# A change to a kernel

A Trainium2 kernel in raw Bass. Each change is traced through the code before it is run; then its result is given, and at the end why.

## The inputs

The reference program's inputs, by name, type and shape:

~~~text
x: float32 [4, 512, 512]
ctx_2048: float32 [4, 1024, 512]
g_xattn: float32 [1]
g_ffn: float32 [1]
L0_xattn_wq: float32 [512, 512]
L0_xattn_bq: float32 [512]
L0_xattn_wkv: float32 [1024, 512]
L0_xattn_bkv: float32 [1024]
L0_xattn_wp: float32 [512, 512]
L0_xattn_bp: float32 [512]
L0_ffn_gate_w: float32 [512, 1536]
L0_ffn_up_w: float32 [512, 1536]
L0_ffn_down_w: float32 [1536, 512]
L0_ffn_gate_scale: float32 [1536]
L0_ffn_up_scale: float32 [1536]
L0_ffn_down_scale: float32 [512]
~~~

## The kernel

This version passes the check below. Parts that the changes do not touch are left out, as marked.

~~~python
from contextlib import ExitStack
import numpy as np
import concourse.bass as bass
from concourse import mybir
ALU = mybir.AluOpType
ACT = mybir.ActivationFunctionType
AX = mybir.AxisListType
F32 = mybir.dt.float32
F16 = mybir.dt.float16
BF16 = mybir.dt.bfloat16
U16 = mybir.dt.uint16
P = 128
B, N, C = 4, 512, 512
M = 1024
H, DH = 16, 32
F = 1536
HG = P // DH
G = H // HG
CT, NT, MT, FT = C // P, N // P, M // P, F // P
SCALE = 1.0 / float(np.sqrt(DH))
EPS = 1e-5
ROUND = 1.5 * 2.0 ** 23
CMAX = 60000.0
FREE_RING, HEAD_RING = (0, 1, 2, 3), (0, 4, 5, 1, 2, 3)
O_BANK, DEN_BANK, PAIR = 4, 5, 6
DIFF, DIFF0 = 4, 2
# ... lines 27 to 37 stand in the diff
              + [f"PROJ{t}" for t in range(NT)] + [f"X2T{c}" for c in range(CT)])
CHAIN = (["V0"] + CHAIN_LAST[0:5] + ["V1", "V2", "V3"] + CHAIN_LAST[5:9] + ["V4"] + CHAIN_LAST[9:13]
         + ["V5", "V6", "V7"] + TURNED + CHAIN_LAST[13:])
PARTS = 2 * NT
# ... lines 42 to 49 stand in the diff
SINGLES = len(DIFFS) - _first
UNIT_MIDS0.update({SINGLES + 2: [("W", 0, 0)], SINGLES + 3: [("W", 1, 0)]})
UNIT_STEPS0[1] = UNIT_STEPS0[1] + [("K", 2, 0)]
UNIT_STEPS0[7] = UNIT_STEPS0[7] + [("K", 3, 0)]
UNIT_LIST0 = [s for u in range(G * MT) for s in UNIT_MIDS0.get(u, []) + UNIT_STEPS0[u]]
def slot(n):
    g, i = divmod(n, PARTS)
    turned = [("S", g - 1, 0)] if i == 1 and g else []
    halved = [("K", 0, 0)] if n == 0 else [("K", g + 1, 0)] if i == 1 and g < G - 1 else []
    before = [("R",) + DIFFS[n - 1][1:]] if n else []
    return turned + before + halved + DIFFS[n:n + 1] if n else halved + DIFFS[:1]
DOWN_AT = {"DOWN0": (2, 6, 10), "DOWN1": (2, 6, 10), "DOWN2": (2, 6), "DOWN3": (1, 8)}
DOWN_AT_LATE = {"DOWN0": (1, 4, 7, 10)}
def beside_products(gates, downs):
    places = [f"K{n}" for n in range(2, 8)] + [f"GU{k}" for k in gates] + [n for n in downs for _ in downs[n]]
    assert len(places) == len(DIFFS) + 2
    steps = {}
    for n, name in enumerate(places):
        steps.setdefault(name, []).append(slot(n) if n <= len(DIFFS) else [("S", G - 1, 0)])
# ... lines 69 to 73 left out
def ffn_seq(b):
    seq = []
    for name in GU_SEQ + (DOWN_SEQ[:1] if b == B - 2 else DOWN_SEQ):
        tops = [f"TOP{s[1]}" for part in AHEAD[b].get(name, []) for s in part if s[0] == "S"]
# ... lines 78 to 88 left out
D_BANK = [{n: k % 8 if k < len(CHAIN) else FREE_RING[(k - len(CHAIN)) % 4] for k, n in enumerate(seq)}
          for seq in D_SEQ[:B - 1]]
_banks = (0, 1, 2, 3, 4, 5, 7, 0, 1, 2, 3, 4, 6, 5, 7, 0)
D_BANK.append({n: _banks[k] if k < len(_banks) else (k + 1) % 8 for k, n in enumerate(D_SEQ[B - 1])})
AHEAD_UNITS = ((11, 13, 15, 17, 19) + tuple(range(SINGLES, SINGLES + 8)), (3,) + tuple(range(8, 25)))
AHEAD_EARLY = (2, 2)
STREAM0 = [s for n in A_SEQ0 for part in STEPS0.get(n, []) for s in part] + UNIT_LIST0
assert [s for s in STREAM0 if s[0] == "D"] == DIFFS
STREAM0 = [s for s in STREAM0 if s[0] in "RSW"]
STREAM = [("R",) + s[1:] for s in DIFFS]
# ... lines 99 to 107 left out
assert _frees == B * len(DIFFS)
UNITS = G * MT
P_RING = (2, 3)
ADDED = (tuple(range(MT - 1)),) * G
ADD_HEADS = 2
ADD_PARTS = HG // ADD_HEADS
ADD_UNITS = [g * MT + t for g in range(G) for t in ADDED[g][1:]]
CTX_CHUNK = 128
CHUNKS = M // CTX_CHUNK
CHUNKS_BY_GATES = ((1, 2, 4, 5, 7, 8, 10, 11),) * 2
# ... lines 118 to 124 stand in the diff
WP_UNITS, WP_ROWS = (0, 1, 3, 4, 6, 7, 9), (6, 9)
W_VARIANCE = 16
W_ALL = 28
# ... lines 128 to 130 left out
assert W_EARLY + sum(W_UNITS) + W_LATE == W_STEPS
W_AHEAD = {"keys1": 5, "shift0": 8, "queries1": 10, "shift1": 13, "stack2": 15, "shift2": 17, "stack3": 19,
           "shift3": 23, "residual": 30}
W_STACK = {2: (15, 15, 15, 15, 15, 16), 3: (19, 19, 19, 20, 20, 22)}
DOWN_FREE = 6
# ... lines 136 to 150 stand in the diff
def hi_count(b, name):
    return b * len(HI_SEQ) + (HI_SEQ0 if b == 0 else HI_SEQ).index(name) + 1
def by_dve(name):
    return name[:2] not in ("OQ", "GU", "SX", "XT")
# ... lines 155 to 167 left out
def copies_count(b, name):
    return b * X_COPIES + TURNED.index(name) + 1
# ... lines 170 to 173 left out
def added(b, u):
    return b > 0 and u % MT in ADDED[u // MT]
def add_count(b, u, j):
    at = u + 1 if u % MT == 0 else u
# ... lines 178 to 197 left out
class Steps:
    def __init__(self, eng, sem):
        self.eng, self.sem, self.n = eng, sem, 0
    def mark(self, ins):
        ins.then_inc(self.sem, 1)
        self.n += 1
        return self.n
    def wait(self, n):
        self.eng.wait_ge(self.sem, n)
def build(nc, ctxT, x, wq, wkvT, wp, gate_w, up_w, down_w, bqT, bkT, bv, bp, gsT, usT, ds,
          g_x, g_f, out):
    with ExitStack() as ctx:
        def sb(name, shape, dt=F32):
            return ctx.enter_context(nc.sbuf_tensor(name, shape, dt))
        def sem(name):
            return ctx.enter_context(nc.semaphore(name))
        ps = ctx.enter_context(nc.psum_tensor("ps", [P, 8, 512], F32))
# ... lines 215 to 237 left out
        sw_q = sb("sw_q", [P, CT])
        sw_p = sb("sw_p", [P, CT])
        small = sb("small", [P, 64])
# ... lines 241 to 256 left out
        xs = sb("xs", [P, NT, C])
        xq = sb("xq", [P, NT, C], BF16)
# ... lines 259 to 274 left out
        x2T = xs[:, :, :].rearrange("p t n -> p (t n)").bitcast(F16).rearrange("p (s c n) -> p s c n", s=2, c=CT)
        tmp = qst[:, 1, :, :].rearrange("p j n -> p (j n)").bitcast(F32).rearrange("p (s n) -> p s n", s=2)
        fus = xq[:, :, :].rearrange("p t n -> p (t n)").bitcast(F32).rearrange("p (s n) -> p s n", s=2)
# ... lines 278 to 281 left out
        bv_rows = r1[0:DH + 1, 3, 0:C // 2].bitcast(F16)
        ones = r1[0:DH + 1, 3, C // 2:C // 2 + P // 2].bitcast(F16)
        sx_bc = r1[:, 0, :]
# ... lines 285 to 289 left out
        xqT = r1[:, 8:10, :].rearrange("p a n -> p (a n)").bitcast(BF16).rearrange("p (c n) -> p c n", c=CT)
# ... lines 291 to 295 left out
        wst = w_up[:, :, :].rearrange("p c f -> p (c f)").bitcast(F32)[:, 0:CT * C].rearrange("p (t c) -> p t c", t=CT)
        wrows = w_down[:, 0:CT, :].bitcast(BF16)
        wdiag = w_down[:, CT:CT + 2, :].rearrange("p a n -> p (a n)").bitcast(F32)
        wkst = vv[:, :, :].rearrange("p (c a) n -> p c (a n)", c=CT)
        cst = r1[:, 0:8, :].rearrange("p (c a) n -> p c (a n)", c=CT)
# ... lines 301 to 308 stand in the diff
            sem("pool_setup"), sem("dve_setup"), sem("act_setup"), sem("pe_setup"), sem("split_hi"), sem("pre_step"))
        w_loaded = [sem("w_loaded0"), sem("w_loaded1"), sem("w_loaded2"), sem("w_loaded3")]
        rows_set = sem("rows_set")
        bv_set, v_out = sem("bv_set"), sem("v_out")
        w_mask, w_magnitude, w_done, w_step = sem("w_mask"), sem("w_magnitude"), sem("w_done"), sem("w_step")
        ctx_in = [sem("ctx_in0"), sem("ctx_in1"), sem("ctx_in2")]
        ctx_hi_done, ctx_ready = sem("ctx_hi_done"), sem("ctx_ready")
        xs_in, xn_ready, x_in, x_biased, stored, x_done = (
            sem("xs_in"), sem("xn_ready"), sem("x_in"), sem("x_biased"), sem("stored"), sem("x_done"))
        a_full, a_free, a_hi, qt_ready = sem("a_full"), sem("a_free"), sem("a_hi"), sem("qt_ready")
        dve_step, var_ready, rstd_ready = sem("dve_step"), sem("var_ready"), sem("rstd_ready")
        xq_ready, diag_ready, oy_ready, oq_ready, oqt_copied, x2_ready = (
            sem("xq_ready"), sem("diag_ready"), sem("oy_ready"), sem("oq_ready"), sem("oqt_copied"), sem("x2_ready"))
        stack_in = [sem("stack_in0"), sem("stack_in1")]
        m_full, m_free, crow_ready = sem("m_full"), sem("m_free"), sem("crow_ready")
        kdiff_ready, diff_full, diff_kept = sem("kdiff_ready"), sem("diff_full"), sem("diff_kept")
        s_full, exp_done, p_used = sem("s_full"), sem("exp_done"), sem("p_used")
        p_dve, acc_read = sem("p_dve"), sem("acc_read")
        o_full, o_out, den_out = sem("o_full"), sem("o_out"), sem("den_out")
        d_full, d_free, x2_hi, silu_done, fu_ready, f_hi, f_ready = (
            sem("d_full"), sem("d_free"), sem("x2_hi"), sem("silu_done"), sem("fu_ready"),
            sem("f_hi"), sem("f_ready"))
        def bank(n, rows=P, dt=F32):
            v = ps[0:rows, n, :]
            return v if dt == F32 else v.bitcast(dt)
        def kept(b, n):
            return kept0[n % 2] if b == 0 else kept1[:, 2 * (n % 2):2 * (n % 2) + 2, :]
        def f2_at(b, part, i):
            if b < B - 2:
                return f2[:, part, i, :]
            k, n = divmod(part * FT + i, 2 * CT)
# ... lines 340 to 345 stand in the diff
            return x_last[:, t, :] if b == B - 1 else xres[:, t, :]
        def crow_rows(g):
            return crow[g // 2 * DH:g // 2 * DH + HG, g % 2, :]
# ... lines 349 to 355 left out
        def down_steps(tiles):
            rows = down_w.rearrange("(c p) f -> p c f", p=P)
            for c in tiles:
# ... lines 359 to 364 left out
        assert len(w_steps) == W_STEPS
        block = ctx.enter_context(nc.Block())
        @block.sync
# ... lines 368 to 380 stand in the diff
                             (bv_bc[:, :], bv.partition_broadcast(P)), (bp_bc[:, :], bp.partition_broadcast(P)),
                             (ds_bc[:, :], ds.partition_broadcast(P))):
                sp.dma_start(dst, src).then_inc(consts_in, 16)
# ... lines 384 to 396 left out
            sp.wait_ge(rows_ready, CT)
            sp.dma_start(wst, wp.rearrange("(t p) c -> p t c", p=P)).then_inc(wp_in, 16)
            def stack(dst_of, sources, g, upto=(0, 0, 0)):
                for dst4, src in enumerate(sources):
# ... lines 401 to 421 left out
            def load_x(b):
                sp.dma_start(xs[:, :, :], x[b].rearrange("(t p) c -> p t c", p=P)).then_inc(xs_in, 16)
# ... lines 424 to 426 left out
            sp.wait_ge(a_free, a_free_count("K1"))
            stack(kst, (khi, khi, klo), 0)
            sp.wait_ge(a_free, a_free_count("Q0"))
            stack(qst, (qhi, qlo, qhi), 0)
            load_weights(W_AHEAD["keys1"])
            sp.wait_ge(a_free, a_free_count("K3"))
# ... lines 433 to 437 left out
            sp.wait_ge(a_free, a_free_count("Q1"))
# ... lines 439 to 441 left out
            for b in range(B):
                for g in range(2, G):
                    if b == 0:
                        load_weights(W_AHEAD[f"stack{g}"])
                    sp.wait_ge(s_full, exp_count(b, (g - 1) * MT - 1, HG - 1))
# ... lines 447 to 457 left out
                if b < B - 1:
                    sp.wait_ge(d_free, d_free_count(b, "Q0"))
# ... lines 460 to 488 left out
        def _(pool):
            nc.gpsimd.memset(identf[:, :], 0.0).then_inc(pool_setup, 1)
            nc.gpsimd.memset(esel[:, :, :], 0.0).then_inc(pool_setup, 1)
            nc.gpsimd.memset(zero[:, :], 0.0).then_inc(pool_setup, 1)
            pool.wait_ge(pool_setup, 1)
            nc.gpsimd.affine_select(out=identf[:, :], in_=identf[:, :], compare_op=ALU.not_equal, fill=1.0,
                                    base=0, pattern=[[-1, P]], channel_multiplier=1).then_inc(pool_setup, 1)
            nc.gpsimd.memset(onesf[:, :], 1.0).then_inc(pool_setup, 1)
            nc.gpsimd.memset(mhalf[:, :], -0.5).then_inc(pool_setup, 1)
            pool.wait_ge(pool_setup, 4)
            nc.gpsimd.tensor_copy(identb[:, :], identf[:, :]).then_inc(pool_setup, 1)
# ... lines 500 to 504 left out
            def split_ctx(b, c):
# ... lines 506 to 508 left out
                cols = slice(c * CTX_CHUNK, (c + 1) * CTX_CHUNK)
# ... lines 510 to 516 left out
            def inverse_deviation(n, tiles=slice(0, NT)):
                pool.wait_ge(var_ready, n)
                nc.gpsimd.tensor_tensor(rstd[:, tiles], mv[:, tiles, 1], mhalf[:, tiles], ALU.pow).then_inc(rstd_ready, 1)
            nc.gpsimd.memset(minus[:, :], -1.0).then_inc(rows_set, 1)
            pool.wait_ge(pool_setup, 7)
            for g in range(G):
                nc.gpsimd.memset(esel[:, g, g:g + 1], 1.0).then_inc(rows_set, 1)
            def round_weights(k):
                w, mag = w_in[W_BUFFER[k]], w_mag[W_BUFFER[k]]
                pool.wait_ge(w_magnitude, k + 1)
                nc.gpsimd.tensor_tensor(w, w, mag, ALU.add).then_inc(w_step, 1)
# ... lines 528 to 539 stand in the diff
            nc.gpsimd.memset(bv_rows[:, :], 0.0).then_inc(bv_set, 1)
            pool.wait_ge(consts_in, 5 * 16)
            for n, row in enumerate((0, DH)):
                pool.wait_ge(bv_set, 2 + n)
                nc.gpsimd.tensor_tensor(bv_rows[row:row + 1, :], bv_bc[row:row + 1, :],
                                        zero[row:row + 1, 0:1].broadcast_to([1, C]), ALU.add).then_inc(bv_set, 1)
# ... lines 546 to 557 left out
            def first_units():
                for k in range(W_STEPS - W_LATE):
                    if k == W_EARLY:
                        pool.wait_ge(a_full, a_count(f"V{MT - 1}"))
                        load_ctx(1, 0)
                    if k == w_at["up", 0, 0]:
                        pool.wait_ge(rows_ready, 2 * CT)
# ... lines 565 to 575 left out
            for b in range(B):
# ... lines 577 to 585 left out
                else:
                    for h in range(2):
                        inverse_deviation(variance_of_x2(b) + h, slice(2 * h, 2 * h + 2))
                if b == 0:
                    for k in range(W_STEPS - W_LATE + W_CHAIN, W_STEPS):
# ... lines 591 to 604 left out
                for c in range(len(CHUNKS_BY_GATES[b]) if ahead else CHUNKS, CHUNKS):
                    chunk(b + 2, c)
        @block.scalar
        def _(act):
# ... lines 609 to 619 stand in the diff
                for t in tiles:
                    act.wait_ge(dve_setup, base + 6 + 2 * (t + 1))
                    nc.scalar.activation(wrows[:, t, :], wst[:, t, :], ACT.Copy, bias=-ROUND).then_inc(rows_ready, 1)
            def x_turned(full, count_of, bank_of):
                act.wait_ge(full, count_of("SX"))
                nc.scalar.copy(sx_bc, bank(bank_of("SX"))).then_inc(x_copied, 1)
                for c in range(CT):
                    act.wait_ge(full, count_of(f"XT{c}"))
                    nc.scalar.copy(xqT[:, c, :], bank(bank_of(f"XT{c}"), dt=BF16)[:, 0:N]).then_inc(x_copied, 1)
            def q_half(n, ct):
                act.wait_ge(qt_ready, n * CT + ct + 1)
                nc.scalar.activation(qhi[:, ct, :], qt[:, ct % 2, :], ACT.Identity,
                                     bias=bq_c[:, ct:ct + 1]).then_inc(a_hi, 1)
            def k_half(full, count, bank_no, n):
                ct, half = divmod(n, 2)
                act.wait_ge(full, count)
                nc.scalar.activation(khi[:, ct, half * 512:(half + 1) * 512], bank(bank_no),
                                     ACT.Identity, bias=bk_c[:, ct:ct + 1]).then_inc(a_hi, 1)
            def first_k_halves(names):
# ... lines 639 to 650 stand in the diff
                    "p (c n) -> p c n", c=2)).then_inc(wq_turned, 1)
# ... lines 652 to 659 stand in the diff
                for s in steps:
                    if s[0] != "D":
                        continue
                    n, first_bank = DIFFS.index(s), diff_bank(b, s)
                    act.wait_ge(diff_full, diff_count(b, s))
                    if n >= 2:
                        act.wait_ge(m_free, FREE_AFTER[b, ("R",) + DIFFS[n - 2][1:]])
                    nc.scalar.activation(kept(b, n), ps[:, first_bank:first_bank + 2, :], ACT.Relu,
                                         scale=2.0).then_inc(diff_kept, 1)
            for c in range(CT):
                if c == CT - 1:
# ... lines 671 to 677 stand in the diff
                    act.wait_ge(a_full, a_count(name))
                    nc.scalar.copy(vv[:, int(name[1:]), :], bank(A_BANK[name])).then_inc(v_out, 1)
            def projection_weights(u):
                if u in WP_ROWS:
                    half = WP_ROWS.index(u)
                    integer_rows(DVE_WP, range(2 * half, 2 * half + 2))
                if ("W", 0, 0) in UNIT_MIDS0.get(u, []):
                    act.wait_ge(consts_in, 5 * 16)
                    act.wait_ge(act_setup, 1)
                    nc.scalar.activation(bp_bc[:, :], bp_bc[:, :], ACT.Copy, scale=tg_c[:, 0:1]).then_inc(act_setup, 1)
                    nc.scalar.activation(ds_bc[:, :], ds_bc[:, :], ACT.Copy, scale=tg_c[:, 1:2]).then_inc(act_setup, 1)
                    act.wait_ge(pe_setup, 2)
                    for half in range(2):
                        nc.scalar.copy(wpT[:, 2 * half:2 * half + 2, :], bank(PAIR + half, dt=BF16).rearrange(
                            "p (c n) -> p c n", c=2)).then_inc(act_setup, 1)
                if ("W", 1, 0) in UNIT_MIDS0.get(u, []):
                    act.wait_ge(pe_setup, 3)
                    nc.scalar.activation(swp_bc[:, :], bank(PAIR), ACT.Copy,
                                         scale=tg_c[:, 0:1]).then_inc(act_setup, 1)
            act.wait_ge(pool_setup, 3)
            for b in range(B):
                nc.scalar.activation(table[:, :], zero[:, :], ACT.Exp)
                for u in range(UNITS):
                    g, t = divmod(u, MT)
# ... lines 702 to 705 left out
                    for j in range(0, HG, heads):
# ... lines 707 to 712 left out
                        nc.scalar.activation(prob[:, s:s + heads, :], ps[:, first_bank:first_bank + heads, :], ACT.Exp,
                                             scale=SCALE).then_inc(exp_done, 1)
                    if t == 0 and g > 0:
                        act.wait_ge(o_full, b * G + g)
                        nc.scalar.copy(oT[:, g - 1, :], bank(O_BANK)).then_inc(o_out, 1)
# ... lines 718 to 720 left out
                nc.scalar.copy(denT, bank(DEN_BANK)).then_inc(den_out, 1)
                nc.scalar.copy(oT[:, G - 1, :], bank(O_BANK)).then_inc(o_out, 1)
                nc.scalar.activation(table[:, :], zero[:, :], ACT.Silu)
                if b < B - 1:
                    for t in range(NT):
                        act.wait_ge(xr_ready, (b + 1) * NT + t + 1)
                        nc.scalar.activation(xq[:, t, :], xs[:, t, :], ACT.Copy, bias=-ROUND).then_inc(xq_ready, 1)
                    act.wait_ge(ctx_ready, (b + 1) * CHUNKS)
                    for t in range(NT):
                        nc.scalar.activation(diag[:, t * P:(t + 1) * P], identf[:, :], ACT.Copy,
                                             scale=sx_in[:, t:t + 1]).then_inc(diag_ready, 1)
                def rounded_outputs(tiles):
                    for t in tiles:
                        act.wait_ge(oy_ready, b * NT + t + 1)
                        nc.scalar.activation(oq[:, t, :], onrm[:, t, :], ACT.Copy, bias=-ROUND).then_inc(oq_ready, 1)
# ... lines 736 to 742 left out
                if b < B - 1:
                    rounded_outputs(range(NT))
                    for c in range(CT):
                        act.wait_ge(d_full, d_full_count(b, f"OQT{c}"))
                        nc.scalar.copy(oqT[:, c, :], bank(d_bank(b, f"OQT{c}"), dt=BF16)[:, 0:N]).then_inc(oqt_copied, 1)
                    x_turned(d_full, lambda name: d_full_count(b, name), lambda name: d_bank(b, name))
                    for c in range(CT):
                        act.wait_ge(d_full, d_full_count(b, f"X2T{c}"))
                        nc.scalar.copy(x2T[:, 0, c, :], bank(d_bank(b, f"X2T{c}"))).then_inc(x2_hi, 1)
# ... lines 752 to 767 left out
                def f_split(i):
                    if i == 0 and b < B - 1:
                        act.wait_ge(d_free, d_free_count(b, f"Q{CT - 1}"))
                    tile, cols = gated(b, i)
                    act.wait_ge(fu_ready, b * FT + i + 1)
                    nc.scalar.copy(f2_at(b, 0, tile)[:, cols], fus[:, i % 2, 0:cols.stop - cols.start]).then_inc(f_hi, 1)
                for i in gates(b):
                    name = f"GU{2 * i}"
                    tile, cols = gated(b, i)
                    width = slice(0, cols.stop - cols.start)
# ... lines 778 to 780 left out
                    nc.scalar.activation(tmp[:, i % 2, width], bank(d_bank(b, name))[:, width], ACT.Silu,
                                         scale=gs_c[:, tile:tile + 1]).then_inc(silu_done, 1)
# ... lines 783 to 792 left out
        def _(dve):
            step = Steps(dve, dve_step)
            setup = [0]
            def chain(ins, wait=True):
                ins.then_inc(dve_setup, 1)
# ... lines 798 to 813 stand in the diff
                    yield
            def scales(src, sx, halves=(range(NT),)):
                for part in halves:
# ... lines 817 to 819 left out
                    yield
# ... lines 821 to 824 left out
            def scaled(src, tiles):
                return [step.mark(nc.vector.tensor_scalar(src[:, t, :], src[:, t, :], rs[:, t:t + 1], 127.0,
                                                          ALU.mult, ALU.min)) for t in tiles]
            def raised(src, tiles, after):
                for t, n in zip(tiles, after):
                    step.wait(n)
                    yield nc.vector.tensor_scalar(src[:, t, :], src[:, t, :], -127.0, ROUND, ALU.max, ALU.add)
            def moments(src, halves=(range(NT),), after=None):
                for part in halves:
# ... lines 834 to 837 left out
                    yield
                step.wait(n)
                nc.vector.memset(small[:, 8:9], 0.0)
# ... lines 841 to 867 left out
            def whole(parts):
                for _ in parts:
                    pass
# ... lines 871 to 874 left out
            def x_ahead(n):
                halves = (range(0, 2), range(2, NT)) if n == 1 else [range(t, t + 1) for t in range(NT)]
                dve.wait_ge(xs_in, (n + 1) * 16)
# ... lines 878 to 880 left out
                for part in halves:
                    for ins in normalised(xs, xs, part):
                        ins.then_inc(xn_ready, 1)
                    yield
                dve.wait_ge(xn_ready, (n + 1) * NT)
# ... lines 886 to 890 left out
                for part in (halves if n == 1 else (range(NT),)):
                    for ins in raised(xs, part, [ends[t] for t in part]):
                        ins.then_inc(xr_ready, 1)
# ... lines 894 to 908 left out
            def q_low(b, n, free):
                dve.wait_ge(a_hi, hi_count(b, f"Q{n}"))
                nc.vector.scalar_tensor_tensor(out=qlo[:, n, :], in0=qt[:, n % 2, :], scalar=bq_c[:, n:n + 1],
                                               in1=qhi[:, n, :], op0=ALU.add, op1=ALU.subtract).then_inc(free, 1)
            def key_difference(b, g):
                dve.wait_ge(a_hi, hi_count(b, f"K{2 * g + 1}"))
                nc.vector.tensor_tensor_reduce(kdiff[:, g % 2, :], khi[:, g, 0:512], khi[:, g, 512:1024], 0.5, -3.0e38,
                                               ALU.subtract, ALU.max, small[:, 9 + g:10 + g]).then_inc(kdiff_ready, 1)
            def maxima(b, steps):
                for s in steps:
# ... lines 919 to 936 left out
                    dve.wait_ge(diff_kept, b * len(DIFFS) + n + 1)
# ... lines 938 to 963 left out
            def ctx_low(c, cols):
                chain(nc.vector.tensor_tensor(ctx_lo[:, c, cols], cst[:, c, cols], ctx_hi[:, c, cols],
                                              ALU.subtract), False)
            for c in range(CT):
                dve.wait_ge(split_hi, 2 * c + 1)
                chain(nc.vector.tensor_tensor(wkv_lo[:, c, 0:C], wkst[:, c, 0:C], wkv_hi[:, c, 0:C], ALU.subtract), False)
                dve.wait_ge(split_hi, 2 * c + 2)
                ctx_low(c, slice(0, 512))
            for c in range(CT):
                dve.wait_ge(split_hi, 2 * CT + c + 1)
                ctx_low(c, slice(512, 1024))
            dve.wait_ge(xs_in, 16)
            whole(moments(xs))
            def first_lows(names):
# ... lines 978 to 1001 stand in the diff
                for t in range(CT):
                    chain(nc.vector.tensor_scalar(wdiag[:, t * P:(t + 1) * P], identf[:, :], sw_p[:, t:t + 1], None,
                                                  ALU.mult), False)
                assert setup[0] == DVE_SETUP, setup[0]
            w_next = [0]
            def w_magnitudes():
                k = w_next[0]
                if k == W_STEPS:
                    return
                w_next[0] += 1
                w, mag = w_in[W_BUFFER[k]], w_mag[W_BUFFER[k]]
                dve.wait_ge(w_loaded[W_BUFFER[k]], 16 * W_COUNT[k])
                if W_BEFORE[k] is not None:
                    dve.wait_ge(w_done, W_BEFORE[k] + 1)
                nc.vector.tensor_scalar(mag.bitcast(U16), w.bitcast(U16).rearrange("p (n h) -> p n h", h=2)[:, :, 1],
                                        0x7F80, None, ALU.bitwise_and).then_inc(w_mask, 1)
                dve.wait_ge(w_mask, k + 1)
                nc.vector.tensor_scalar(mag, mag, 2.0 ** -6, 1.5 * 2.0 ** 20, ALU.max, ALU.mult).then_inc(w_magnitude, 1)
            def v_tile(full, count, bank_no, free, mt):
                dve.wait_ge(full, count)
                nc.vector.tensor_tensor(vv[:, mt, :], bank(bank_no), bv_bc[:, :], ALU.add).then_inc(free, 1)
            def down_tile(b, t, at, name):
                dve.wait_ge(d_full, d_full_count(at, name))
                if t >= 2:
                    dve.wait_ge(x_done, b * NT + t - 1)
                nc.vector.tensor_tensor(down[:, t % 2, :], bank(d_bank(at, name)), ds_bc[:, :],
                                        ALU.mult).then_inc(d_free, 1)
# ... lines 1029 to 1037 stand in the diff
                if n >= 2:
# ... lines 1039 to 1054 stand in the diff
                    ahead = x_ahead(1)
                for u in range(UNITS):
                    g, t = divmod(u, MT)
                    if b == 0:
# ... lines 1059 to 1066 left out
                    for _ in range(W_UNITS[u] if b == 0 else 0):
                        w_magnitudes()
                if not last:
                    assert next(ahead, "end") == "end"
                def next_v(*tiles):
                    for mt in tiles:
                        if not last:
                            v_tile(d_full, d_full_count(b, f"V{mt}"), d_bank(b, f"V{mt}"), d_free, mt)
# ... lines 1075 to 1164 left out
                if not last:
                    dve.wait_ge(x_copied, copies_count(b + 1, "SX"))
                    for n in range(CT):
                        name = f"Q{n}"
                        dve.wait_ge(d_full, d_full_count(b, name))
                        if n >= 2:
                            dve.wait_ge(d_free, d_free_count(b, f"Q{n - 2}"))
# ... lines 1172 to 1221 left out
        def _(pe):
            def turn(out, blocks, last=None):
                for k, r in enumerate(blocks):
                    ident = identf if r.dtype == F32 else identb
                    mm = nc.tensor.transpose(out[:, k * P:(k + 1) * P], r, ident[:, :])
                if last is not None:
                    mm.then_inc(last, 1)
                return mm
            def turn_weights(first_bank):
                for c in range(CT):
                    out = bank(first_bank + c // 2, dt=BF16)[:, (c % 2) * C:(c % 2 + 1) * C]
                    mm = turn(out, [wrows[:, t, c * P:(c + 1) * P] for t in range(CT)])
# ... lines 1234 to 1240 stand in the diff
                        mm.then_inc(last, 1)
                    elif between and (k + 1) % every == 0:
                        between.pop(0)()
                assert not between
            def v_product(out, mt, last, between=(), bias=()):
                m = slice(mt * P, (mt + 1) * P)
                pair(out, [t for k in range(CT) for t in (
                    (ctx_hi[:, k, m], wkv_hi[:, k, C:2 * C]), (ctx_lo[:, k, m], wkv_hi[:, k, C:2 * C]),
                    (ctx_hi[:, k, m], wkv_lo[:, k, C:2 * C]))] + list(bias), last, between, True)
            def k_product(out, n, full, between=()):
                ct, half = divmod(n, 2)
                o, m = slice(ct * P, (ct + 1) * P), slice(half * 512, (half + 1) * 512)
                terms = [t for k in range(CT) for t in (
                    (wkv_hi[:, k, o], ctx_hi[:, k, m]), (wkv_hi[:, k, o], ctx_lo[:, k, m]),
                    (wkv_lo[:, k, o], ctx_hi[:, k, m]))]
                pair(out, terms, full, between)
            def q_product(out, n, full):
                pair(out, [(wqT[:, k, n * P:(n + 1) * P], xqT[:, k, :]) for k in range(CT)], full)
# ... lines 1259 to 1263 left out
            def turn_x(out_bank, n, full):
                turn(bank(out_bank, dt=BF16), [xq[:, t, n * P:(n + 1) * P] for t in range(NT)], full)
            def difference(b, s):
                _, g, i = s
                n, first_bank = DIFFS.index(s), diff_bank(b, s)
                if i == 0:
                    pe.wait_ge(a_hi, hi_count(b, f"Q{g}"))
                    pe.wait_ge(kdiff_ready, b * G + g + 1)
                if n == 0 and b == 0:
                    pe.wait_ge(a_free, max(a_free_count(name) for name in A_BANK if name[0] in "KVQ"
                                           and not by_act(name) and A_BANK[name] in (DIFF, DIFF + 1)))
                elif n == 0:
                    pe.wait_ge(x_copied, copies_count(b, f"XT{CT - 1}"))
# ... lines 1277 to 1279 left out
                else:
                    pe.wait_ge(v_out, v_out_count(f"V{MT - 1}"))
# ... lines 1282 to 1291 left out
            def released(b, before):
# ... lines 1293 to 1296 left out
                elif before in TURNED:
                    pe.wait_ge(x_copied, copies_count(b + 1, before))
# ... lines 1299 to 1304 left out
            def maxima(b, s):
# ... lines 1306 to 1311 left out
                if kind == "S" and b > 0:
                    name = f"TOP{g}"
                    bank_free(b - 1, name)
                    pe.wait_ge(m_free, FREE_AFTER[b, ("R", g, PARTS - 1)])
                    turn_maxima(bank(d_bank(b - 1, name), HG), g, d_full)
# ... lines 1317 to 1323 stand in the diff
                    pe.wait_ge(act_setup, 5 + before[1][1])
                else:
                    pe.wait_ge(m_free, FREE_AFTER[before])
                if kind == "W" and g == 0:
                    pe.wait_ge(rows_ready, 2 * CT)
                    turn_weights(PAIR)
                    return
                if kind == "W":
                    pe.wait_ge(dve_setup, DVE_SETUP)
# ... lines 1333 to 1337 left out
                if kind == "S":
# ... lines 1339 to 1341 left out
                for k in range(2):
                    j = 2 * (i % 2) + k
                    rows = slice(j * DH, (j + 1) * DH)
# ... lines 1345 to 1347 left out
            def scores(b, u, j):
                g, t = divmod(u, MT)
# ... lines 1350 to 1353 left out
                if single(b, u):
                    if u == 0 and j < 2:
                        pe.wait_ge(v_out, max(v_out_count(n) for n in A_BANK if by_act(n) and A_BANK[n] == first_bank))
# ... lines 1357 to 1360 left out
                elif b == 0 and first_bank == DIFF0:
                    pe.wait_ge(diff_kept, len(DIFFS))
# ... lines 1363 to 1373 left out
            def values(b, u):
                g, t = divmod(u, MT)
                if u == 0 and b == 0:
                    pe.wait_ge(v_out, v_out_count(f"V{MT - 1}"))
                    pe.wait_ge(m_free, FREE_AFTER[0, ("R",) + DIFFS[_first - 1][1:]])
                if u == 0:
                    pe.wait_ge(diff_kept, sum(diff_bank(b, s) == DIFF for s in DIFFS) + b * len(DIFFS))
# ... lines 1381 to 1405 left out
            def totals(b, g):
                pe.wait_ge(p_dve, add_count(b, g * MT + ADDED[g][-1], HG - 1))
# ... lines 1408 to 1412 left out
            def a_wait(name):
                same = [n for n in A_SEQ0[:A_SEQ0.index(name)] if A_BANK[n] == A_BANK[name]]
                if same and same[-1] in TURNED:
                    pe.wait_ge(x_copied, copies_count(0, same[-1]))
                elif same and by_act(same[-1]):
                    pe.wait_ge(v_out, v_out_count(same[-1]))
                elif same:
                    pe.wait_ge(a_free, a_free_count(same[-1]))
            for c in range(CT):
                pe.wait_ge(split_hi, 2 * c + 2)
                for part, (wk, ctx_part) in enumerate(((wkv_hi, ctx_hi), (wkv_lo, ctx_hi), (wkv_hi, ctx_lo))):
                    if part > 0:
                        pe.wait_ge(dve_setup, 2 * c + part)
                    for name in K_SEQ0[:CT]:
                        o = slice(int(name[1:]) // 2 * P, (int(name[1:]) // 2 + 1) * P)
                        first, final = c == 0 and part == 0, c == CT - 1 and part == 2
                        mm = nc.tensor.matmul(bank(A_BANK[name]), wk[:, c, o], ctx_part[:, c, 0:512],
                                              start=first, stop=final)
                        if final:
                            mm.then_inc(a_full, 1)
            for k, name in enumerate(K_SEQ0):
                if k < CT:
                    continue
                if k == CT:
# ... lines 1437 to 1446 stand in the diff
                if by_act(name):
                    pe.wait_ge(bv_set, 5)
# ... lines 1449 to 1473 stand in the diff
            for b in range(B):
                last = b == B - 1
                for u in range(UNITS):
                    g, t = divmod(u, MT)
# ... lines 1478 to 1496 left out
                for name in d_seq(b):
# ... lines 1498 to 1557 left out
                    elif kind == "Q":
                        if n == 0:
                            pe.wait_ge(x_copied, (b + 2) * X_COPIES)
# ... lines 1561 to 1628 left out
~~~

## The check

Each version is built for the chip and then run in the instruction-level simulator with its race detector on. The run must end, and the outputs must be finite and agree with the reference within bounds. A version can fail by a data race, a semaphore race, a deadlock, NaN or inf, wrong values, a read of memory that it has not written, or a refusal by the build. The simulator fills memory that was never written with NaN and refuses most reads of bytes that still belong to an earlier tile.

## Change 1, to the kernel above

~~~diff
--- before.py
+++ after.py
@@ -27,11 +27,11 @@
 SCORES = ((0, 2), (0, 6, 2))
 K_SEQ0 = [f"K{n}" for n in (0, 2, 4, 6, 1, 3, 5, 7)]
 TURNED = ["SX"] + [f"XT{c}" for c in range(CT)]
-EARLY_V = ["V0", "V1"]
-A_SEQ0 = (K_SEQ0 + EARLY_V + TURNED + [f"Q{c}" for c in range(CT)]
-          + [f"V{m}" for m in range(len(EARLY_V), MT)])
-A_BANK = {n: HEAD_RING[k % 6] for k, n in enumerate(A_SEQ0[:-MT + len(EARLY_V)])}
-A_BANK.update({f"V{m}": FREE_RING[(m - 1) % 4] for m in range(len(EARLY_V), MT)})
+A_SEQ0 = K_SEQ0 + TURNED + [f"Q{c}" for c in range(CT)] + [f"V{m}" for m in range(MT)]
+A_BANK = {n: HEAD_RING[k % 6] for k, n in enumerate(K_SEQ0)}
+A_BANK.update(SX=5, XT0=6, XT1=6, XT2=7, XT3=7, Q0=6, Q1=7, Q2=1, Q3=2)
+A_BANK.update({f"V{m}": FREE_RING[(m - 1) % 4] for m in range(MT)})
+CHUNKS0 = (slice(0, 1), slice(1, 2), slice(2, CT))
 HI_SEQ = [f"Q{c}" for c in range(CT)] + [f"K{n}" for n in range(8)]
 HI_SEQ0 = [n for n in A_SEQ0 if n[0] in "QK"]
 CHAIN_LAST = (["DEN"] + [f"O{t}" for t in range(NT)] + [f"OQT{c}" for c in range(CT)]
@@ -42,8 +42,8 @@
 DIFFS = [("D", g, i) for g in range(G) for i in range(PARTS)]
 def rest(n):
     return [("R",) + DIFFS[n][1:]] + DIFFS[n + 1:n + 2]
-STEPS0 = {"Q3": [DIFFS[:1]], "V2": [rest(0), rest(1)], "V3": [rest(2), rest(3)], "V4": [rest(4), rest(5)],
-          "V5": [rest(6), rest(7)], "V6": [[("S", 0, 0)], rest(8)], "V7": [rest(9), []]}
+STEPS0 = {"Q3": [DIFFS[:1]], "V0": [rest(0)], "V1": [rest(1), rest(2)], "V2": [rest(3)], "V3": [rest(4), rest(5)],
+          "V4": [rest(6)], "V5": [rest(7)], "V6": [[("S", 0, 0)], rest(8)], "V7": [rest(9), []]}
 _first = 10
 UNIT_STEPS0 = {u: rest(_first + u) if _first + u < len(DIFFS) else [] for u in range(G * MT)}
 UNIT_MIDS0 = {PARTS * g - _first: [("S", g - 1, 0)] for g in range(2, G + 1)}
@@ -118,7 +118,7 @@
 CHUNK_BUFFERS = (None, 1, 2, 2)
 WCH = 512
 W_STEPS = 3 * (C * F // P // WCH)
-W_EARLY, W_LATE = MT - len(EARLY_V), 6
+W_EARLY, W_LATE = 6, 6
 W_CHAIN = 2
 W_NONE = (3, 6, 9, 11, 13, 15, 17, 19)
 W_UNITS = tuple(int(u not in W_NONE) for u in range(UNITS))
@@ -136,15 +136,15 @@
 STACK_DMAS = 6 * HG + 1
 X_COPIES = 1 + CT
 DVE_LOW = CT + 2 * CT
-DVE_WQ = DVE_LOW + 14
+DVE_WQ = DVE_LOW + 6
 DVE_WP = DVE_WQ
 DVE_SETUP = DVE_WP + 18
 def a_count(name):
     return A_SEQ0.index(name) + 1
 def by_act(name):
-    return name[0] == "V" and name not in EARLY_V
+    return name[0] == "V"
 def v_out_count(name):
-    return int(name[1:]) - len(EARLY_V) + 1
+    return int(name[1:]) + 1
 def a_free_count(name):
     assert not by_act(name)
     return sum(n[0] not in "SX" and not by_act(n) for n in A_SEQ0[:A_SEQ0.index(name) + 1])
@@ -301,8 +301,9 @@
         gates_in = sem("gates_in")
         biases_in, minus_in, wq_turned = sem("biases_in"), sem("minus_in"), sem("wq_turned")
         consts_in, wq_in, wp_in, wv_in = sem("consts_in"), sem("wq_in"), sem("wp_in"), sem("wv_in")
-        wk_in = [sem("wk_in0"), sem("wk_in1"), sem("wk_in2"), sem("wk_in3")]
-        c0_in = [sem("c0_in0"), sem("c0_in1"), sem("c0_in2"), sem("c0_in3"), sem("c0_in4")]
+        wk_in = [sem("wk_in0"), sem("wk_in1"), sem("wk_in2")]
+        c0_in = [sem("c0_in0"), sem("c0_in1"), sem("c0_in2"), sem("c0_in3")]
+        wq_raised, wq_clipped = sem("wq_raised"), sem("wq_clipped")
         rows_ready, wv_low, xr_ready, x_copied = (
             sem("rows_ready"), sem("wv_low"), sem("xr_ready"), sem("x_copied"))
         pool_setup, dve_setup, act_setup, pe_setup, split_hi, pre_step = (
@@ -340,6 +341,8 @@
             return (ctx_hi, ctx_lo, wkv_hi)[k][:, n // 2, n % 2 * N:(n % 2 + 1) * N]
         def gated(b, i):
             return (i, slice(0, N)) if b < B - 1 else (i % FT, slice(i // FT * HALF, (i // FT + 1) * HALF))
+        def turned_half(c):
+            return bank(A_BANK[f"XT{c}"], dt=BF16)[:, c % 2 * N:(c % 2 + 1) * N]
         def gates(b):
             return range(FT if b < B - 1 else 2 * FT)
         def residual(b, t):
@@ -368,13 +371,13 @@
         def _(sp):
             wkv_rows = wkvT.rearrange("(c p) o -> p c o", p=P)
             ctx_rows = ctxT[0].rearrange("(c p) m -> p c m", p=P)
-            for c in range(CT):
-                sp.dma_start(wkst[:, c, 0:C], wkv_rows[:, c, 0:C]).then_inc(wk_in[c], 16)
-                sp.dma_start(cst[:, c, 0:512], ctx_rows[:, c, 0:512]).then_inc(c0_in[c], 16)
-            sp.dma_start(cst[:, :, 512:1024], ctx_rows[:, :, 512:1024]).then_inc(c0_in[CT], 16)
+            for k, chunks in enumerate(CHUNKS0):
+                sp.dma_start(wkst[:, chunks, 0:C], wkv_rows[:, chunks, 0:C]).then_inc(wk_in[k], 16)
+                sp.dma_start(cst[:, chunks, 0:512], ctx_rows[:, chunks, 0:512]).then_inc(c0_in[k], 16)
+            sp.dma_start(cst[:, :, 512:1024], ctx_rows[:, :, 512:1024]).then_inc(c0_in[len(CHUNKS0)], 16)
+            sp.dma_start(xs[:, :, :], x[0].rearrange("(t p) c -> p t c", p=P)).then_inc(xs_in, 16)
             sp.dma_start(bk_c[:, :], bkT).then_inc(biases_in, 16)
             sp.dma_start(bq_c[:, :], bqT).then_inc(biases_in, 16)
-            sp.dma_start(xs[:, :, :], x[0].rearrange("(t p) c -> p t c", p=P)).then_inc(xs_in, 16)
             sp.dma_start(wst, wq.rearrange("(t p) c -> p t c", p=P)).then_inc(wq_in, 16)
             sp.dma_start(wkst[:, :, C:2 * C], wkv_rows[:, :, C:2 * C]).then_inc(wv_in, 16)
             for dst, src in ((gs_c[:, :], gsT), (us_c[:, :], usT),
@@ -528,12 +531,11 @@
                 pool.wait_ge(w_step, k + 1)
                 nc.gpsimd.tensor_tensor(w_steps[k][1], w, mag, ALU.subtract).then_inc(w_done, 1)
             inverse_deviation(1)
-            pool.wait_ge(xn_ready, NT)
+            pool.wait_ge(xr_ready, NT)
             for c in range(CT):
                 pool.wait_ge(split_hi, 3 * CT + c + 1)
                 nc.gpsimd.tensor_tensor(wkv_lo[:, c, C:2 * C], wkst[:, c, C:2 * C], wkv_hi[:, c, C:2 * C],
                                         ALU.subtract).then_inc(wv_low, 1)
-            pool.wait_ge(xr_ready, NT)
             pool.wait_ge(dve_setup, DVE_LOW)
             pool.wait_ge(split_hi, 3 * CT)
             nc.gpsimd.memset(ones[:, :], 1.0).then_inc(bv_set, 1)
@@ -609,11 +611,11 @@
             act.wait_ge(pool_setup, 3)
             nc.scalar.activation(table[:, :], zero[:, :], ACT.Tanh)
             for c in range(CT):
-                act.wait_ge(wk_in[c], 16)
+                act.wait_ge(wk_in[min(c, 2)], 16)
                 nc.scalar.copy(wkv_hi[:, c, 0:C], wkst[:, c, 0:C]).then_inc(split_hi, 1)
-                act.wait_ge(c0_in[c], 16)
+                act.wait_ge(c0_in[min(c, 2)], 16)
                 nc.scalar.copy(ctx_hi[:, c, 0:512], cst[:, c, 0:512]).then_inc(split_hi, 1)
-            act.wait_ge(c0_in[CT], 16)
+            act.wait_ge(c0_in[len(CHUNKS0)], 16)
             for c in range(CT):
                 nc.scalar.copy(ctx_hi[:, c, 512:1024], cst[:, c, 512:1024]).then_inc(split_hi, 1)
             def integer_rows(base, tiles=range(CT)):
@@ -639,12 +641,17 @@
                 for name in names:
                     k_half(a_full, a_count(name), A_BANK[name], int(name[1:]))
             act.wait_ge(biases_in, 2 * 16)
-            first_k_halves(K_SEQ0[:4])
+            first_k_halves(K_SEQ0[:6])
+            act.wait_ge(dve_setup, DVE_WQ)
+            for t in range(CT):
+                nc.scalar.activation(wst[:, t, :], wst[:, t, :], ACT.Copy, bias=ROUND,
+                                     scale=small[:, CT + t:CT + t + 1]).then_inc(wq_raised, 1)
+            for t in range(CT):
+                act.wait_ge(wq_raised, t + 1)
+                nc.scalar.activation(wrows[:, t, :], wst[:, t, :], ACT.Copy, bias=-ROUND).then_inc(rows_ready, 1)
             act.wait_ge(wv_in, 16)
             for c in range(CT):
                 nc.scalar.copy(wkv_hi[:, c, C:2 * C], wkst[:, c, C:2 * C]).then_inc(split_hi, 1)
-            integer_rows(DVE_LOW)
-            first_k_halves(K_SEQ0[4:6])
             act.wait_ge(pe_setup, 1)
             for half in range(2):
                 nc.scalar.copy(wqT[:, 2 * half:2 * half + 2, :], bank(6 + half, dt=BF16).rearrange(
@@ -652,8 +659,13 @@
             for t in range(NT):
                 act.wait_ge(xr_ready, t + 1)
                 nc.scalar.activation(xq[:, t, :], xs[:, t, :], ACT.Copy, bias=-ROUND).then_inc(xq_ready, 1)
-            first_k_halves(K_SEQ0[6:8])
-            x_turned(a_full, a_count, lambda name: A_BANK[name])
+            first_k_halves(K_SEQ0[6:7])
+            act.wait_ge(a_full, a_count("SX"))
+            nc.scalar.copy(sx_bc, bank(A_BANK["SX"])).then_inc(x_copied, 1)
+            for c in range(CT):
+                act.wait_ge(a_full, a_count(f"XT{c}"))
+                nc.scalar.copy(xqT[:, c, :], turned_half(c)).then_inc(x_copied, 1)
+            first_k_halves(K_SEQ0[7:8])
             act.wait_ge(gates_in, 2 * 16)
             nc.scalar.activation(tg_c[:, :], g_c[:, :], ACT.Tanh).then_inc(act_setup, 1)
             def differences(b, steps):
@@ -671,7 +683,7 @@
                     for part in STEPS0[f"Q{c}"]:
                         differences(0, part)
                 q_half(0, c)
-            for name in A_SEQ0[-MT + len(EARLY_V):]:
+            for name in A_SEQ0[-MT:]:
                 for part in STEPS0.get(name, []):
                     differences(0, part)
                 if by_act(name):
@@ -798,16 +810,17 @@
                 setup[0] += 1
                 if wait:
                     dve.wait_ge(dve_setup, setup[0])
-            def quantise_weight(dst_scale):
-                tiles = range(CT)
-                for t in tiles:
+            def weight_scales(dst_scale):
+                for t in range(CT):
                     chain(nc.vector.tensor_reduce(small[:, t:t + 1], wst[:, t, :], AX.X, ALU.max,
                                                   apply_absolute_value=True), t == CT - 1)
                     if t % 2:
                         yield
                 chain(nc.vector.tensor_scalar(dst_scale[:, :], small[:, 0:CT], 1.0 / 127.0, 1e-8, ALU.mult, ALU.max))
                 chain(nc.vector.reciprocal(small[:, CT:2 * CT], dst_scale[:, :]))
-                for t in tiles:
+            def quantise_weight(dst_scale):
+                yield from weight_scales(dst_scale)
+                for t in range(CT):
                     w = wst[:, t, :]
                     chain(nc.vector.tensor_scalar(w, w, small[:, CT + t:CT + t + 1], 127.0, ALU.mult, ALU.min))
                     chain(nc.vector.tensor_scalar(w, w, -127.0, ROUND, ALU.max, ALU.add), False)
@@ -978,24 +991,24 @@
                 for name in names:
                     k_low(0, int(name[1:]), A_BANK[name], a_free)
             dve.wait_ge(biases_in, 2 * 16)
+            dve.wait_ge(wq_in, 16)
+            whole(weight_scales(sw_q))
+            assert setup[0] == DVE_WQ, setup[0]
             first_lows(K_SEQ0[:2])
-            dve.wait_ge(wq_in, 16)
-            whole(quantise_weight(sw_q))
-            assert setup[0] == DVE_WQ, setup[0]
             dve.wait_ge(rstd_ready, 1)
             for ins in normalised(xs, xs):
                 ins.then_inc(xn_ready, 1)
             dve.wait_ge(xn_ready, NT)
             first_scales = scales(xs, sx_in)
-            first_lows(K_SEQ0[2:3])
             next(first_scales)
-            first_lows(K_SEQ0[3:5])
+            dve.wait_ge(rows_ready, CT)
+            nc.vector.tensor_scalar(wrows[:, :, :], wrows[:, :, :], 127.0, -127.0, ALU.min, ALU.max).then_inc(wq_clipped, 1)
             whole(first_scales)
             for ins in raised(xs, range(NT), scaled(xs, range(NT))):
                 ins.then_inc(xr_ready, 1)
             dve.wait_ge(pool_setup, 7)
             scale_diagonals()
-            first_lows(K_SEQ0[5:])
+            first_lows(K_SEQ0[2:7])
             def projection_weights():
                 dve.wait_ge(wp_in, 16)
                 yield from quantise_weight(sw_p)
@@ -1029,9 +1042,6 @@
                 dve.wait_ge(d_free, d_free_count(at, name))
                 nc.vector.tensor_tensor(residual(b, t), residual(b, t), down[:, t % 2, :], ALU.add).then_inc(x_done, 1)
             wp_parts = projection_weights()
-            dve.wait_ge(consts_in, 5 * 16)
-            for n in range(len(EARLY_V)):
-                v_tile(a_full, a_count(f"V{n}"), A_BANK[f"V{n}"], a_free, n)
             key_difference(0, 0)
             dve.wait_ge(x_copied, 1)
             for n in range(CT):
@@ -1039,16 +1049,19 @@
                     dve.wait_ge(a_free, a_free_count(f"Q{n - 2}"))
                 dve.wait_ge(a_full, a_count(f"Q{n}"))
                 q_scaled(n, bank(A_BANK[f"Q{n}"]))
+                if n == 1:
+                    first_lows(K_SEQ0[7:])
                 if 1 <= n < CT - 1:
                     q_low(0, n - 1, a_free)
-            for n in range(len(EARLY_V), MT):
-                if n == len(EARLY_V) + 1:
+            for n in range(MT):
+                if n == 3:
                     key_difference(0, 1)
                 for k, part in enumerate(STEPS0.get(f"V{n}", [])):
                     maxima(0, part)
-                    if n == len(EARLY_V):
-                        q_low(0, CT - 2 + k, a_free)
-                w_magnitudes()
+                    if n < 2 and k == 0:
+                        q_low(0, CT - 2 + n, a_free)
+                if n >= MT - W_EARLY:
+                    w_magnitudes()
             for b in range(B):
                 last = b == B - 1
                 if b == 0:
@@ -1234,7 +1247,7 @@
                 mm.then_inc(pe_setup, 1)
             def pair(out, terms, last, between=(), behind=False):
                 between = list(between)
-                every = len(terms) // (len(between) + (0 if between and behind else 1))
+                every = len(terms) // (max(len(between), 2) if between and behind else len(between) + 1)
                 for k, (l, r) in enumerate(terms):
                     mm = nc.tensor.matmul(out, l, r, start=(k == 0), stop=(k == len(terms) - 1))
                     if k == len(terms) - 1:
@@ -1317,7 +1330,7 @@
                     return
                 before = PREVIOUS[b, s]
                 if before is None:
-                    pe.wait_ge(wq_turned, 2)
+                    pe.wait_ge(a_free, a_free_count("Q1"))
                 elif before[1][0] == "S":
                     pe.wait_ge(crow_ready, before[0] * G + before[1][1] + 1)
                 elif before[1][0] == "W":
@@ -1437,10 +1450,9 @@
                     pe.wait_ge(dve_setup, 3 * CT)
                 a_wait(name)
                 k_product(bank(A_BANK[name]), int(name[1:]), a_full)
-                if k == 5:
-                    pe.wait_ge(pool_setup, 7)
-                    pe.wait_ge(rows_ready, CT)
-                    turn_weights(6)
+            pe.wait_ge(pool_setup, 7)
+            pe.wait_ge(wq_clipped, 1)
+            turn_weights(6)
             def first_v(n):
                 name = f"V{n}"
                 a_wait(name)
@@ -1449,25 +1461,22 @@
                 v_product(bank(A_BANK[name]), n, a_full, [lambda part=part: [maxima(0, s) for s in part]
                                                           for part in STEPS0.get(name, [])],
                           [(ones[:, :], bv_rows[:, :])] if by_act(name) else ())
-            pe.wait_ge(wv_low, CT)
-            for n in range(len(EARLY_V)):
-                first_v(n)
             pe.wait_ge(diag_ready, NT)
             a_wait("SX")
             scales_product(bank(A_BANK["SX"]), a_full)
             pe.wait_ge(xq_ready, NT)
             for n in range(CT):
-                a_wait(f"XT{n}")
-                turn_x(A_BANK[f"XT{n}"], n, a_full)
+                pe.wait_ge(wq_turned, n // 2 + 1)
+                turn(turned_half(n), [xq[:, t, n * P:(n + 1) * P] for t in range(NT)], a_full)
             pe.wait_ge(x_copied, X_COPIES)
-            pe.wait_ge(wq_turned, 2)
             for n in range(CT):
                 a_wait(f"Q{n}")
                 q_product(bank(A_BANK[f"Q{n}"]), n, a_full)
+            pe.wait_ge(wv_low, CT)
             for part in STEPS0[f"Q{CT - 1}"]:
                 for s in part:
                     maxima(0, s)
-            for n in range(len(EARLY_V), MT):
+            for n in range(MT):
                 first_v(n)
             pe.wait_ge(rows_set, 1 + G)
             pe.wait_ge(minus_in, 16)
~~~

### Trace

1. Hunks in order.
 - `A_SEQ0`, `A_BANK`: V0 and V1 move behind the Q tiles. SX goes to bank 5, XT0/XT1 to bank 6, XT2/XT3 to bank 7, and Q0..Q3 to 6, 7, 1, 2.
 - `STEPS0` places D/R/S steps anew. `W_EARLY` is written 6. `DVE_WQ` is `DVE_LOW + 6`. `by_act` and `v_out_count` cover all V.
 - `wk_in` and `c0_in` shrink; `wq_raised` and `wq_clipped` are new; `turned_half` is new. Loads use three chunks, and x comes before the biases.
 - Pool drops `xn_ready` and waits `xr_ready` sooner.
 - ACT raises and rounds wq itself, copies XT through `turned_half`, and converts K7 after them.
 - DVE computes only the wq scales, clips `wrows`, reorders the K lows and drops the early V tiles.
 - PE: `pair` spacing, first R wait, `turn_weights` after all K, XT two to a bank, all V last.

2. Setup counts. `DVE_LOW` is 4+8 = 12. `weight_scales` chains four reductions, one scalar operation and one reciprocal, so 18 = `DVE_WQ`. The projection adds 14+4 = 18, which matches `DVE_SETUP`. Its `integer_rows` base still skips six before two per tile. `W_EARLY` was 8-2 = 6 and stays 6; `n >= MT - W_EARLY` gives n = 2..7, six calls.

3. New wq path. ACT waits `dve_setup` 18, so `small[:, 4:8]` is written. It writes `wst` with `wq_raised`, and `act.wait_ge(wq_raised, t + 1)` orders its own read. `wst` comes from `wq_in`, which DVE awaited. `rows_ready` 4 releases both the DVE clip and the wp load, and the last `wst` reads are in those instructions. PE waits `wq_clipped` 1, and ACT rewrites `wrows` for wp only after `pe_setup` 1. The Trainium skill gives ACTIVATE as func(scale*in+bias) with one fused rounding, so the integers are right and the later ±127 clip is exact in bf16. Values hold.

4. Can the head deadlock? K banks are 0, 4, 5, 1, 2, 3, 0, 4. K5 needs `a_free` 1 and K7 needs 2; DVE's `first_lows(K_SEQ0[:2])` gives both after ACT's first two halves. ACT's six halves need K0..K3, none of which waits on wq. DVE then normalises, waits `rows_ready` 4, and clips; PE turns; ACT copies both halves of wqT, rounds x, and converts K5. DVE's `first_lows(K_SEQ0[2:7])` includes K5, which ACT reaches without needing SX. SX at bank 5 waits for K4 (`a_free` 3). No cycle here.

5. The `a_free` order on DVE: K0, K2, then five K (7), then K7 at n=1 (8), Q0 (9), Q1 at n=2 (10), Q2 in V0 (11), Q3 in V1 (12). `a_free_count` gives the same numbers. At n=2 DVE waits 9, at n=3 it waits 10; both are already issued. `a_hi` runs six K, K5, K7, then Q, which is `HI_SEQ0`. These agree.

6. V stage. V0 to V3 use banks 3, 0, 1, 2. They wait on K3 (6), K5 (7), Q2 (11) and Q3 (12). Q2's release follows R0's maxima, issued inside V0; Q3's follows R1, inside V1. D0 in banks 4 and 5 waits `a_free` 8 for K7, with SX already copied through `x_copied` 5. R0 in the pair at bank 6 waits Q1 = 10, which also covers Q0. The second-bank D lines are partly left out, so nothing is claimed there.

7. `pair` with 13 terms: one callback gives every = 6, popped at k=5, and the guard `elif between` skips k=11; two pop at k=5 and k=11. The closing assertion holds.

8. Removed waits. DVE loses `consts_in` 80, but its next `bv_bc` use is `next_v`. Pool waits 80 before `bv_set`, PE waits `bv_set` 5 before V0, and DVE's later waits follow from V work, so that read is ordered. Pool losing `xn_ready` is covered by `xr_ready`. V0's ACT write into `vv`, which is `wkst`, follows PE's `wv_low` 4. The ones and bias rows sit in r1 after `split_hi` 12 and `dve_setup` 12.

9. Now the XT banks. PE runs, for n = 0..3, `pe.wait_ge(wq_turned, n // 2 + 1)` and `turn(turned_half(n), ..., a_full)`.
 - n=0: wait 1, write bank 6 bf16 columns 0:512, increment `a_full` to 10.
 - n=1: the same wait, already met; write bank 6 columns 512:1024, `a_full` 11.
 - n=2 and n=3 do likewise in bank 7 after wait 2.
 
 ACT waits `a_full` at `a_count("XT0")` = 10 and copies `turned_half(0)` out of bank 6. Does anything hold PE's XT1 transposes until that copy ends, or hold the copy until XT1 ends? PE's next x wait, `pe.wait_ge(x_copied, X_COPIES)`, stands after all four. The copy waits only 10, not 11. The former `a_wait(f"XT{n}")` with separate banks is gone.

10. The byte ranges are disjoint: 0:1024 against 1024:2048 of the 2 KiB bank. That does not settle it. The Trainium skill, on PSUM, says a TensorE write and a ScalarE read of one bank and quadrant at once is `PSUM_COLLISION`, even at disjoint columns, and must be guarded by bank. Both accesses cover all 128 partitions. XT2/XT3 in bank 7 repeat it.

11. Does timing hide it? ACT first copies SX, which may let PE finish XT1 before XT0 is read, but no semaphore makes that so. `turn_weights` also packs two halves into a bank, yet increments `pe_setup` only once after all writes, so it lacks this exposure. Q0's write to bank 6 follows `x_copied` 5.

12. Weighing: counts, waits, aliases and arithmetic close. What remains is the unordered XT0 copy against XT1 transposes in bank 6, and the same pair in bank 7. The forecast is a race report for a bank conflict. The doubt is whether the detector orders by bank or only by bytes and time, since disjoint bytes would give correct values.

Verdict before the run: it fails with a data race (chance of passing: 46 in 100).

### Result

The version failed with a data race.

~~~text
PsumBankConflict: PSUM bank conflict (core 0): Activation READ(ps) and the earlier PE WRITE(ps) both use PSUM bank 6, partitions 0-31, and nothing orders them: the earlier instruction is PE instruction #124 and engine Activation is only synchronized with PE instructions through #120.
Prior Instruction I-5473 :  PE Matmult out=[dt.bfloat16@ps_set+7040:[[8192, 128], [1, 128]]] in=[dt.bfloat16@identb_set:[[128, 128], [1, 128]], dt.bfloat16@xq_set+1664:[[2048, 128], [1, 128]]] start_tensor_calc=True stop_tensor_calc=True is_transpose=True tile_size=(128, 128) tile_position=(0, 0)  update:S[a_full]++1
Current Instruction I-1203 : ACT TensorCopy wait:S[a_full]>=10 out=[dt.bfloat16@r1_set+8192:[[12288, 128], [1, 512]]] in=[dt.bfloat16@ps_set+6144:[[8192, 128], [1, 512]]]  update:S[x_copied]++1
~~~

## Trying a fix

Steps 9 and 10 found it: `a_full` at 10 covers PE #120, XT0's last transpose, while #124 is XT1's last, reading `xq_set+1664` and writing `ps_set+7040` in bank 6; ACT reads from 6144. The copy must await its pair's last tile; XT2 and XT3 share the slip.

~~~diff
--- before.py
+++ after.py
@@ -664,5 +664,5 @@
             nc.scalar.copy(sx_bc, bank(A_BANK["SX"])).then_inc(x_copied, 1)
             for c in range(CT):
-                act.wait_ge(a_full, a_count(f"XT{c}"))
+                act.wait_ge(a_full, a_count(f"XT{c // 2 * 2 + 1}"))
                 nc.scalar.copy(xqT[:, c, :], turned_half(c)).then_inc(x_copied, 1)
             first_k_halves(K_SEQ0[7:8])
~~~

The waits become 11, 11, 13, 13, so each bank's transposes end before ACT reads it. XT1 and XT3 need only `wq_turned` 1 and 2, both raised earlier on ACT, so no cycle forms. No increment or count changes. Bank 7 may be written while bank 6 is read, which is allowed. The remaining risk is a second fault in left-out lines, such as those of the difference banks or `small`. Chance of passing: 86 in 100.

The patched version passed the check.

The run confirms the order in both banks as the checker sees it; the patched version was not run on a chip. The patch cures the fault and gives up copying XT0 or XT2 while its pair's second tile is turned. "XT1 and XT3 need only `wq_turned` 1 and 2" is too narrow: `pe.wait_ge(xq_ready, NT)` stands before them too, also raised earlier on ACT. The risk named in left-out lines did not show.

## Why change 1 failed

The deciding rule is on the Trainium skill's PSUM page: a TensorE write and a ScalarE read in one bank and quadrant collide even at disjoint columns. Before the change, XT0..XT3 had banks 3, 0, 4, 5, so no copy shared its bank with the next turn. A chip would be harmed if the two overlap: status 1004 and wrong read data, by that page. Not run.

The trace in hindsight. The forecast was right. Step 9 decided it, and step 10 supplied the bank rule. Step 4's "ACT's six halves need K0..K3" is false: `K_SEQ0[:6]` is K0, K2, K4, K6, K1, K3; its conclusion survives, since all six banks differ. Step 8's "Pool waits 80 before `bv_set`" is too broad: the memsets of `ones` and `bv_rows` increment it first, and of the printed increments only the row writes come after; PE's wait for 5 still covers them. The result settles step 12's doubt: the checker orders by bank. Step 10's second pair, XT2 and XT3 in bank 7, has the same fault by the code, though the message names only bank 6; the patched version waits 13 there. Step 6 left unprinted D lines open.

To carry over. When a change packs two TensorE outputs into one PSUM bank on the same partitions, check that semaphores order every write against the reads by another engine: either the read waits for the later write, as in the patch, or the later write waits for the read. Disjoint columns of one bank and quadrant do not separate the accesses; different banks or quadrants do.
